# A change to a kernel

A Trainium2 kernel in raw Bass. Each change is traced through the code before it is run; then its result is given, and at the end why.

## The inputs

From the reference program:

~~~python
kernel_name = 'mk_adaln_d1_jaxref_r8_867e32'
_drawn_inputs = setup_inputs
def setup_inputs(seed: int=0):
    np.random.seed(seed)
    _w = jnp.asarray
    def _L0_attn_setup():
        import jax, jax.numpy as jnp
        import numpy as np
        import math
        D_MODEL = 128
        NUM_HEADS = 16
        D_K = D_MODEL // NUM_HEADS
        B, S = (2, 256)
        def _linear_weight(key, out_f, in_f):
            return jax.random.normal(key, (out_f, in_f), jnp.float32) * math.sqrt(2.0 / in_f)
        key = jax.random.key(seed)
        ks = jax.random.split(key, 5)
        x = jax.random.normal(ks[0], (B, S, D_MODEL), jnp.float32)
        return {'x': x, 'Wq': _linear_weight(ks[1], D_MODEL, D_MODEL), 'bq': jnp.zeros((D_MODEL,), jnp.float32), 'Wk': _linear_weight(ks[2], D_MODEL, D_MODEL), 'bk': jnp.zeros((D_MODEL,), jnp.float32), 'Wv': _linear_weight(ks[3], D_MODEL, D_MODEL), 'bv': jnp.zeros((D_MODEL,), jnp.float32), 'Wo': _linear_weight(ks[4], D_MODEL, D_MODEL), 'bo': jnp.zeros((D_MODEL,), jnp.float32)}
    _L0_attn_in = _L0_attn_setup()
    def _L0_ffn_setup():
        import jax, jax.numpy as jnp
        import numpy as np
        B, T, E = (2, 256, 128)
        NEXP, TOPK, INTER = (8, 2, 176)
        key = jax.random.key(seed)
        ks = jax.random.split(key, 5)
        s = 0.02
        return {'x': jax.random.normal(ks[0], (B, T, E), dtype=jnp.float32), 'gate_w': jax.random.normal(ks[1], (NEXP, E), dtype=jnp.float32) * s, 'wg': jax.random.normal(ks[2], (NEXP, INTER, E), dtype=jnp.float32) * s, 'wu': jax.random.normal(ks[3], (NEXP, INTER, E), dtype=jnp.float32) * s, 'wd': jax.random.normal(ks[4], (NEXP, E, INTER), dtype=jnp.float32) * s}
    _L0_ffn_in = _L0_ffn_setup()
    _L0_c = _w((lambda *s: np.random.randn(*s).astype(np.float32) * 0.05)(16, 128))
    _L0_wmod = _w((lambda *s: np.random.randn(*s).astype(np.float32) * 0.05)(128, 6 * 128) * 128 ** (-0.5))
    _d = {'L0_attn_x': _L0_attn_in['x'], 'L0_attn_Wq': _L0_attn_in['Wq'], 'L0_attn_bq': _L0_attn_in['bq'], 'L0_attn_Wk': _L0_attn_in['Wk'], 'L0_attn_bk': _L0_attn_in['bk'], 'L0_attn_Wv': _L0_attn_in['Wv'], 'L0_attn_bv': _L0_attn_in['bv'], 'L0_attn_Wo': _L0_attn_in['Wo'], 'L0_attn_bo': _L0_attn_in['bo'], 'L0_ffn_gate_w': _L0_ffn_in['gate_w'], 'L0_ffn_wg': _L0_ffn_in['wg'], 'L0_ffn_wu': _L0_ffn_in['wu'], 'L0_ffn_wd': _L0_ffn_in['wd'], 'L0_c': _L0_c, 'L0_wmod': _L0_wmod}
    _x0 = _d['L0_attn_x']
    _d['L0_attn_x'] = jax.random.normal(jax.random.fold_in(jax.random.key(seed), 1), (16, 512, 128), dtype=_x0.dtype)
    del _x0
    return _d
def setup_inputs(seed=0):
    import zlib
    import numpy as np
    out = dict(_drawn_inputs(seed))
    spreads = {'L0_attn_bq': (0.0, 0.687),
     'L0_attn_bk': (0.0, 0.8),
     'L0_attn_bv': (0.0, 0.1),
     'L0_attn_bo': (0.0, 0.327)}
    factors = {'L0_ffn_gate_w': 8.0, 'L0_ffn_wg': 8.0, 'L0_ffn_wu': 8.0, 'L0_ffn_wd': 8.0}
    for name, (base, spread) in spreads.items():
        noise = np.random.default_rng([zlib.crc32(name.encode()), seed]).standard_normal(out[name].shape)
        drawn = base * np.exp(spread * noise) if base else spread * noise
        out[name] = jnp.asarray(drawn.astype(out[name].dtype))
    for name, factor in factors.items():
        out[name] = (out[name] * factor).astype(out[name].dtype)
    return out
~~~

## The kernel

This version passes the check below. Parts that the changes do not touch are left out, as marked.

~~~python
import math
from contextlib import ExitStack
import concourse.bass as bass
import numpy as np
from concourse import mybir
F32 = mybir.dt.float32
BF16 = mybir.dt.bfloat16
I32 = mybir.dt.int32
U32 = mybir.dt.uint32
ALU = mybir.AluOpType
ACT = mybir.ActivationFunctionType
AX = mybir.AxisListType
P = 128
NB, S, D = 16, 512, 128
NH, DK = 16, 8
NE, INTER = 8, 176
QT = S // P
NT = NB * QT
HID = NE * INTER
NC = HID // P
HALF = INTER // 2
EPS = 1e-5
SCALE = 1.0 / math.sqrt(DK)
PAIRS = NH // 2
GROUP = 4
NG = NH // GROUP
NS = NB * NG
# ... lines 28 to 30 left out
VW = 32
STACK_DMAS = 18
# ... lines 33 to 39 stand in the diff
FULL = SBB * QT
REGION = FULL + 1
REGIONS = NE + 1
TILES = 2 * SBB * QT + NE
X_ROWS = NSB * REGIONS * REGION * P
XW = D + 2
BLANKS = 2 * NSB * NE
Y_ROWS = 2 * NB * S + BLANKS * P
# ... lines 48 to 61 stand in the diff
        return f(n)
    assert f(n + 4) - f(n + 2) == f(n + 2) - f(n)
# ... lines 64 to 72 left out
    before = i - TURN if i >= TURN else max(j for j in range(last + 1) if j % TURN == i % TURN) - last - 1
    return i % TURN, i - before
def along(eng, sem, f, q, d):
    v = f(q) if d is None else d * (f(q + 1) - f(q)) + f(q)
    if not isinstance(v, int) or v > 0:
        eng.wait_ge(sem, v)
# ... lines 79 to 82 left out
        step = {5: ("h2T", b - 2, NB), 9: ("score", b - 2, NB), 14: ("where", b - 2, NB)}.get(k)
    elif r == 0:
        step = ("shift", s + 1, NS)
    elif r == 1:
        step = ("o", s - 2, NS)
    else:
        step = {3: ("v", b + 1, NB), 6: ("hT", b + 2, NB), 7: ("oT", b - 1, NB), 10: ("y", b - 1, NB),
                11: ("x1", b - 1, NB), 14: ("q", b + 2, NB), 15: ("k", b + 2, NB)}.get(k)
# ... lines 91 to 96 left out
def adaln_block(nc, x, Wq, bq, Wk, bk, Wv, bv, Wo, bo, gate_w, wg, wu, wd, c, wmod,
                ident_c, tri_c, rank_c, slots_c, map_c, place_c, out):
    with ExitStack() as ctx:
        def sb(name, shape, dt=F32):
            return ctx.enter_context(nc.sbuf_tensor(name, shape, dt))
        def sem(name):
            return ctx.enter_context(nc.semaphore(name))
# ... lines 104 to 107 left out
        xs_d = nc.dram_tensor("xs_d", [X_ROWS, XW], F32, kind="Internal").ap()
        ys_d = nc.dram_tensor("ys_d", [Y_ROWS, D], F32, kind="Internal").ap()
        x1_d = nc.dram_tensor("x1_d", [NB, S, D], F32, kind="Internal").ap()
        ident = sb("ident", [P, P])
        identb = sb("identb", [P, P], BF16)
        tri = sb("tri", [P, P])
        ones = sb("ones", [P, P])
        blank = sb("blank", [P, XW - 1 + BLANKS])
        place = sb("place", [P, 2 * QT + BLANKS])
        maps = sb("maps", [1, MAP_N])
# ... lines 118 to 136 left out
        probs = sb("probs", [P, 2, GROUP, QT * S])
# ... lines 138 to 146 left out
        q_st = [[sb(f"q_st{i}_{side}", [P, PAIRS, S], BF16) for side in range(2)] for i in range(2)]
        k_st = [sb(f"k_st{i}", [P, PAIRS, S], BF16) for i in range(2)]
# ... lines 149 to 158 left out
        one = sb("one", [P, 1])
# ... lines 160 to 180 left out
        before = sb("before", [P, 2, NE])
        chosen_n = sb("chosen_n", [P, NE])
# ... lines 183 to 194 stand in the diff
        hid = [part(INTER) for _ in range(2)]
        hid_t = [part(2 * P)[0:HALF] for _ in range(2)]
        y_sum = [part(2 * S) for _ in range(2)]
# ... lines 198 to 220 stand in the diff
        misc_bf = misc.bitcast(BF16)
# ... lines 222 to 250 left out
        exps_done = sem("exps_done")
# ... lines 252 to 257 left out
        x1_stored = sem("x1_stored")
# ... lines 259 to 263 left out
        h2_ready = sem("h2_ready")
# ... lines 265 to 274 stand in the diff
        xt_taken = sem("xt_taken")
# ... lines 276 to 278 left out
        hidt_ready = sem("hidt_ready")
# ... lines 280 to 286 stand in the diff
        gates_loaded = sem("gates_loaded")
        last_loaded = [sem(f"last_loaded{i}") for i in range(SBB)]
# ... lines 289 to 292 left out
        SETUP_W, SETUP_GC, SETUP_MOD, SETUP_FFN = 0, 1, 2, 3
        FFN_GROUPS = ([(w, c0, min(4, NC - c0), P) for w in range(2) for c0 in range(0, NC, 4)]
# ... lines 295 to 300 stand in the diff
            def load_const(dst, src):
# ... lines 302 to 349 left out
            def load_x_r(n, d):
                wait(sp, misc_drained, lambda n: at["x1", n - 1] + 1 if n else 0, n, d)
                b = batch_of(n, d)
                sp.dma_start(x_r[:, :, :], x[b].rearrange("(t p) d -> p t d", p=P)).then_inc(xr_loaded, 16)
                sp.dma_start(prm_t[:, :], prm_d[b]).then_inc(xr_loaded, 16)
# ... lines 355 to 391 left out
            def store_x1(n, d):
                wait(sp, misc_drained, lambda n: at["x1", n] + 1, n, d)
                b = batch_of(n, d)
                sp.dma_start(x1_d[b].rearrange("(t p) d -> p t d", p=P), x1_s[:, :, :]).then_inc(x1_stored, 16)
            def load_row(n, d):
                wait(sp, route_step, lambda n: ROUTE_STEPS * (n - 1), n, d)
                b = batch_of(n, d)
                sp.dma_start(row[n % 2][:, :], row_d[bass.ds(b, 1), 0:ROW_G].to_broadcast([P, ROW_G])
                             ).then_inc(row_loaded[n % 2], 16)
            def batch(b, d=None):
                if b + 2 < NB:
                    load_x_a(b + 2, d)
                if 0 <= b < NB:
                    stack_shift(b, 1, d)
                if b + 1 < NB:
                    store_parts(1, b + 1, d)
                    load_stacks(b + 1, d)
                if 0 <= b - 1 < NB:
                    load_x_r(b - 1, d)
                if 0 <= b < NB:
                    stack_shift(b, 2, d)
                if 0 <= b < NB:
                    stack_shift(b, 3, d)
                if b + 1 < NB:
                    stack_shift(b + 1, 0, d)
                if 0 <= b - 1 < NB:
                    store_x1(b - 1, d)
                    load_row(b - 1, d)
                if b + 2 < NB:
                    store_parts(0, b + 2, d)
# ... lines 422 to 426 left out
            for i in range(NSB):
                for e in range(NE):
                    r0 = ((i * REGIONS + NE) * REGION + e) * P
                    n = (NSB + i) * NE + e
                    sp.dma_start(xs_d[r0:r0 + P, :], blank[:, n:n + XW]).then_inc(blank_stored, 16)
# ... lines 432 to 439 stand in the diff
                    skip_runtime_bounds_check_because="a place within its expert's region, or behind its last row")[1]
            def fill(i):
                for e in range(0, NE, 4):
                    n = NE * i + e
                    for j, r0 in enumerate(values(fill_row[:, n:n + 4], X_ROWS - P)):
                        sp.dma_start(xs_d[bass.ds(r0, P), :], blank[:, n + j:n + j + XW]).then_inc(filled, 16)
            def load_tile(m, q, d, row):
                along(sp, y_stored[m % SLOTS], lambda q: 16 * ((PAIR * q + m) // SLOTS), q, d)
                sp.dma_start(x_in[m % SLOTS], xs_d[bass.ds(row, P), :]).then_inc(x_loaded[m % SLOTS], 16)
# ... lines 449 to 453 left out
            def load_sums(j, q, d):
# ... lines 455 to 460 left out
                sp.dma_start(gate_l[j], row_d[bass.ds(b, 1), ROW_G:ROW_N].to_broadcast([P, D])).then_inc(sums_loaded[j], 16)
            def store_out(j, q, d):
                along(sp, sum_step[j], lambda q: 6 * (q - LAG + 1), q, d)
                n = 2 * (q - LAG) + j
                b = n if d is None else d * 2 + n
# ... lines 466 to 498 stand in the diff
                sp.dma_start(by_tile(x1_last[i]), x1_d[NB - SBB + i].rearrange("(t p) d -> p t d", p=P)
                             ).then_inc(last_loaded[i], 16)
            pair(NPAIR - 1)
            for m in range(SLOTS):
                sp.wait_ge(y_stored[m], 16 * NTILE // SLOTS)
# ... lines 504 to 515 left out
        def _(pe):
# ... lines 517 to 545 left out
            def misc_step(kind, n, g, d):
# ... lines 547 to 585 left out
                elif kind == "where":
# ... lines 587 to 592 left out
                    mm = pe.matmul(misc[:, 0:QT * NE], ones[:, :], before[:, 0:1, :].to_broadcast([P, QT, NE]),
                                   start=False, stop=True)
                mm.then_inc(misc_filled, 1)
            def misc_steps(b, k, end, d):
                step = misc_at(b, k, end)
                if step:
                    kind, n = step
                    if kind in ("shift", "o"):
# ... lines 601 to 608 stand in the diff
                    side, j = hh % 2, 2 * g + hh // 2
                    hs, gs, bs = hh ^ 1, (g + 2) % NG, b + (g + 2) // NG
                    side_s, js = hs % 2, 2 * gs + hs // 2
                    for t in range(QT):
                        if exps:
                            if hh == 0 and t == 0:
                                wait(pe, shift_stacked, lambda b: 64 * (NG * b + g + 1), b, d)
                            bank, ago = turn(QT * k + t)
# ... lines 617 to 628 left out
                    if 0 <= s - 1 < NS:
# ... lines 630 to 635 left out
                        for i in range(GROUP):
                            mm = pe.matmul(ps[VW * i:VW * (i + 1), PV_BANK, :], v_aug[bp % 2][:, hh, GROUP * gp + i, :],
                                           probs[:, gp % 2, i, S * hh:S * (hh + 1)], start=(hh == 0), stop=(hh == QT - 1))
# ... lines 639 to 644 stand in the diff
            for b in range(-1, FIRST):
                batch(b)
# ... lines 647 to 662 stand in the diff
                for i, w in enumerate((wg_t, wu_t)):
                    mm = pe.matmul(ps[:, GU_BANK + m % 2, INTER * i:INTER * (i + 1)], x_t[m % 2],
                                   w[:, :, :].rearrange("p c h -> p (c h)")[:, bass.ds(e * INTER, INTER)],
                                   start=True, stop=True)
# ... lines 667 to 675 stand in the diff
                along(pe, hidt_taken, lambda q: PAIR * q + m + 1, q, d)
                along(pe, y_taken, lambda q: PAIR * q + m - 1, q, d)
                for i in range(2):
                    mm = pe.matmul(ps[:, Y_BANK + m % 2, 0:D], hid_t[m % 2][:, P * i:P * (i + 1)],
# ... lines 680 to 682 left out
            def pair(q, d=None):
                experts = {}
                def read_experts(m, back=0):
                    place_q = slice(q - back, q - back + 1) if d is None else bass.ds(d + (q - back), 1)
                    experts.update(zip(range(m - back * PAIR, min(m + 4, PAIR) - back * PAIR), nc.values_load_multi_w_load_instructions(
                        tile_expert[:, place_q, m:m + 4].rearrange("p q m -> p (q m)"),
                        engines=[mybir.EngineType.PE], min_val=0, max_val=NE - 1,
                        skip_runtime_bounds_check_because="a count of at most NE experts, limited to NE - 1")[1]))
                if PAIR * q < NTILE:
# ... lines 692 to 701 stand in the diff
                        read_experts((PAIR - 2) // 4 * 4, 1)
                    if 0 <= i - 1 < NTILE:
# ... lines 704 to 713 stand in the diff
        def _(act):
# ... lines 715 to 719 left out
            bank = ps[:, SETUP_W % 2, :]
# ... lines 721 to 725 left out
            bank = ps[:, SETUP_GC % 2, :]
# ... lines 727 to 746 left out
            def misc_drain(kind, n, d):
# ... lines 748 to 761 left out
                elif kind == "y":
# ... lines 763 to 770 stand in the diff
                        if hh == 0 and t == 2 and 0 <= s - 2 < NS:
# ... lines 772 to 774 left out
                            act.copy(o_aug[g % 2][:, :], ps[:, PV_BANK, :]).then_inc(pv_taken, 1)
# ... lines 776 to 779 left out
                        step = misc_at(b, k, 0)
                        if t == 1 and step and step[0] == "h2T":
                            misc_drain(*step, d)
                    if k == 13 and 0 <= b - 2 < NB:
                        wait(act, route_step, lambda b: ROUTE_STEPS * (b - 2) + 13, b, d)
                        act.activation(odds[:, 0, :], top[:, 3, :], ACT.Exp).then_inc(odds_ready, 1)
                    if 2 <= k < 2 + QT and b + 2 < NB:
                        normalise(b + 2, d, [k - 2])
# ... lines 788 to 793 stand in the diff
            misc_drain("k", 0, None)
            for b in range(-1, FIRST):
                batch(b)
# ... lines 797 to 811 stand in the diff
                        act.activation(silu[m % 2], ps[:, GU_BANK + m % 2, 0:INTER], ACT.Silu).then_inc(silu_done, 1)
                    if 0 <= i - 2 < NTILE:
                        along(act, y_ready, lambda q: PAIR * q + m - 1, q, d)
# ... lines 815 to 825 stand in the diff
        def _(dve):
            steps = [0]
            def settled(ins):
                steps[0] += 1
                ins.then_inc(dve_step, 1)
                dve.wait_ge(dve_step, steps[0])
# ... lines 832 to 963 left out
            def norm_step(i, n, d):
# ... lines 965 to 969 left out
                else:
# ... lines 971 to 977 left out
                    elif i % 3 == 0:
                        ins = dve.tensor_tensor(t, t, v, ALU.mult)
                    else:
                        ins = dve.scalar_tensor_tensor(y, t, 1.5, y, ALU.add, ALU.mult)
# ... lines 982 to 984 left out
            NORM_AT = [54 + i for i in range(LN_STEPS)]
            ROUTER_AT = ([BATCH_TILES + 38 + i for i in range(14)]
                         + [BATCH_TILES + 58 + i for i in range(13)])
            def later_steps(b, spot, d):
                for lag in (1, 2, 3):
                    n, place = b - lag, BATCH_TILES * (lag - 1) + spot
                    if 0 <= n < NB:
                        if place in NORM_AT:
# ... lines 993 to 1000 stand in the diff
                    for t in range(QT):
# ... lines 1002 to 1009 left out
                        if looks:
                            hs = hh ^ 1
                            wait(dve, scores_ready, lambda b: 16 * (NG * b + g + 2) + 4 * hh + t + 1, b, d)
                            bank = turn(QT * (GROUP * ((g + 2) % NG) + hh) + t)[0]
# ... lines 1014 to 1023 left out
                    if looks and hh == GROUP - 1:
# ... lines 1025 to 1029 left out
                        dve.tensor_scalar(high, m, -1.0, None, ALU.mult).then_inc(shift_high, 1)
                        wait(dve, shift_high, lambda b: NG * b + g + 3, b, d)
                        dve.scalar_tensor_tensor(low, m, -1.0, high, ALU.mult, ALU.subtract).then_inc(shift_ready, 1)
                    step = misc_at(b, k, 1)
                    if step and step[0] in ("shift", "o"):
# ... lines 1035 to 1086 stand in the diff
            def sum_part(j, i, q, d):
                op, half = divmod(i, 2)
# ... lines 1089 to 1094 left out
                if op == 0:
                    ins = dve.tensor_tensor(y, y, y_sum[j][:, S + half * S // 2:S + (half + 1) * S // 2], ALU.add)
                elif op == 1:
                    ins = gated(y, gate_l[j])
                else:
                    ins = dve.tensor_tensor(y, y, x1_l[j][:, own], ALU.add)
                ins.then_inc(sum_step[j], 1)
            SUM_AT = [PAIR - 8, PAIR - 7]
            def pair(q, d=None):
                for m in range(PAIR):
                    i = PAIR * q + m
# ... lines 1106 to 1124 stand in the diff
            pair(NPAIR)
            dve.wait_ge(gates_loaded, 16)
            for i in range(SBB):
                y = y_last[i][:, 0:S]
                dve.wait_ge(last_loaded[i], 48)
                dve.tensor_tensor(y, y, y_last[i][:, S:2 * S], ALU.add).then_inc(last_step, 1)
# ... lines 1131 to 1135 left out
        def _(pool):
# ... lines 1137 to 1163 left out
            def second_norm(n, d):
                rstd, nmr = (ln2[:, v, :].unsqueeze(2).to_broadcast([P, QT, D]) for v in (1, 2))
                scale, shift_by = (row[n % 2][:, c0:c0 + D].unsqueeze(1).to_broadcast([P, QT, D]) for c0 in (ROW_C, ROW_S))
                to, again = (h2[n % 2][:, v, :, 0:D] for v in range(2))
                wait(pool, row_loaded[n % 2], lambda n: 16 * (n // 2 + 1), n, d)
                wait(pool, route_step, lambda n: ROUTE_STEPS * n, n, d)
                wait(pool, ln_step, lambda n: LN_STEPS * (n + 1), n, d)
                pool.tensor_tensor(to, x1_s[:, :, :], rstd, ALU.mult).then_inc(ln2_step, 1)
                wait(pool, ln2_step, lambda n: 3 * n + 1, n, d)
                pool.tensor_tensor(to, to, nmr, ALU.add).then_inc(ln2_step, 1)
                wait(pool, ln2_step, lambda n: 3 * n + 2, n, d)
                pool.tensor_tensor(to, to, scale, ALU.mult).then_inc(ln2_step, 1)
# ... lines 1176 to 1185 stand in the diff
                if 0 <= b - 2 < NB:
                    second_norm(b - 2, d)
                if 0 <= b - 3 < NB:
                    scatter(b - 3, d)
                if b + 2 < NB:
                    split("q", b + 2, d)
                    split("k", b + 2, d)
            split("q", 0, None)
            split("k", 0, None)
            for b in range(-1, FIRST):
                batch(b)
# ... lines 1197 to 1214 stand in the diff
def shape_constants():
# ... lines 1216 to 1218 left out
    slots = np.zeros((NB, 2 + NE), f32)
# ... lines 1220 to 1229 stand in the diff
            "rank_c": np.ascontiguousarray(rank), "slots_c": slots, "map_c": maps.astype(f32)[None, :], "place_c": place.astype(f32)}
# ... lines 1231 to 1242 left out
~~~

## The check

Each version is built for the chip and then run in the instruction-level simulator with its race detector on. The run must end, and the outputs must be finite and agree with the reference within bounds. A version can fail by a data race, a semaphore race, a deadlock, NaN or inf, wrong values, a read of memory that it has not written, or a refusal by the build. The simulator fills memory that was never written with NaN and refuses most reads of bytes that still belong to an earlier tile.

## Change 1, to the kernel above

~~~diff
--- before.py
+++ after.py
@@ -33,7 +33,7 @@
 PRM = 12
 RSTD, NMR, CA, SA, GA, GABO = 0, 4, 8, 9, 10, 11
 ST_BANK, S_BANK, PV_BANK, MISC_BANK = 0, 3, 6, 7
-XT_BANK, GU_BANK, HT_BANK, Y_BANK = 0, 2, 4, 6
+XT_BANK, GU_BANK, HT_BANK, Y_BANK = 0, 1, 3, 4
 TURN = 3
 SBB = 8
 NSB = NB // SBB
@@ -48,14 +48,18 @@
 NTILE = NSB * TILES
 PAIR = 2 * TILES // SBB
 NPAIR = NTILE // PAIR
-SLOTS = 9
-AHEAD = 4
+SLOTS = 18
+AHEAD = 7
 LAG = SBB // 2
 PADDED = -(-PAIR // 4) * 4
 ROW_C, ROW_S, ROW_KEEP, ROW_AT, ROW_BASE, ROW_G = (sum((D, D, 1, 1, NE)[:i]) for i in range(6))
 ROW_N = ROW_G + D
-MAP_TILE, MAP_TRI, MAP_THR, MAP_BASE, MAP_FILL, MAP_N = (sum((TILES, NE * NE, FULL, NTILE, NSB * NE)[:i]) for i in range(6))
+MAP_TILE, MAP_TRI, MAP_THR, MAP_FILL, MAP_N = (sum((TILES, NE * NE, FULL, NSB * NE)[:i]) for i in range(5))
+MAP_STEPS = 14
 ROOT_SEED = float(0x5F3759DF)
+LATE = [(NB, k) for k in range(GROUP, NH)] + [(NB + 1, k) for k in range(NH)] + [(NB + 2, k) for k in range(2)]
+LATE_PAIRS = 2
+MAP_BURST = 3
 LN_STEPS, ROUTE_STEPS = 12, 25
 def lin(f, n, d):
     if d is None:
@@ -183,12 +187,13 @@
         chosen_all = sb("chosen_all", [P, NB, NE])
         rows_f = sb("rows_f", [P, 2 * QT])
         rows_o = sb("rows_o", [P, 2 * QT], U32)
-        spare = probs[:, :, :, :].rearrange("p a b s -> p (a b s)")
-        taken = [0]
-        def part(n):
-            taken[0] += n
-            return spare[:, taken[0] - n:taken[0]]
-        x_in = [part(XW) for _ in range(SLOTS)]
+        def parts(area):
+            taken = [0]
+            def part(n):
+                taken[0] += n
+                return area[:, taken[0] - n:taken[0]]
+            return part
+        part = parts(probs[:, :, :, :].rearrange("p a b s -> p (a b s)"))
         y_out = [part(D) for _ in range(SLOTS)]
         x_t = [part(P) for _ in range(2)]
         silu = [part(INTER) for _ in range(2)]
@@ -198,23 +203,24 @@
         x1_l = [part(S) for _ in range(2)]
         gate_l = [part(D) for _ in range(2)]
         gate_last = part(SBB * D)
-        y_last = [q_st[i // 4][i // 2 % 2][:, :, :].rearrange("p j s -> p (j s)").bitcast(F32)[:, 2 * S * (i % 2):2 * S * (i % 2 + 1)]
-                  for i in range(SBB)]
-        x1_last = [k_st[i // 4][:, :, :].rearrange("p j s -> p (j s)").bitcast(F32)[:, S * (i % 4):S * (i % 4 + 1)]
-                   for i in range(SBB)]
-        counts = part(NSB * NE).rearrange("p (s e) -> p s e", e=NE)
-        needs = part(NSB * NE * FULL)[0:1]
-        need = part(NSB * NE)[0:1]
-        uptos = part(NSB * NE * NE)[0:1]
-        upto = part(NSB * NE)[0:1]
-        done = part(NSB * TILES * NE)[0:1]
-        owner = part(NTILE)[0:1]
-        start = part(NTILE + PADDED)[0:1]
-        taken[0] += -taken[0] % 4
-        first_row = part(8)[0:1].bitcast(I32)
+        x1_last = [part(S) for _ in range(SBB)]
+        y_last = [part(2 * S) for _ in range(SBB // 2)]
+        def stack(st):
+            return st[:, :, :].rearrange("p j s -> p (j s)").bitcast(F32)
+        x_in = [stack((q_st[0][0], k_st[0])[i % 2])[:, XW * (i // 2):XW * (i // 2 + 1)] for i in range(SLOTS)]
+        part = parts(stack(q_st[0][1]))
         tile_row = part(NPAIR * PADDED)[0:1].bitcast(I32).rearrange("p (q m) -> p q m", m=PADDED)
         tile_expert = part(NPAIR * PADDED)[0:1].bitcast(I32).rearrange("p (q m) -> p q m", m=PADDED)
         fill_row = part(NSB * NE)[0:1].bitcast(I32)
+        counts = part(NE)
+        needs = part(NE * FULL)[0:1].rearrange("p (e k) -> p e k", k=FULL)
+        need = part(NE)[0:1]
+        uptos = part(NE * NE)[0:1].rearrange("p (e f) -> p e f", f=NE)
+        upto = part(NE)[0:1]
+        done = part(TILES * NE)[0:1].rearrange("p (i e) -> p i e", e=NE)
+        owner = part(TILES)[0:1]
+        start = part(TILES)[0:1]
+        y_last = y_last + [stack(q_st[1][i // 2])[:, 2 * S * (i % 2):2 * S * (i % 2 + 1)] for i in range(SBB - len(y_last))]
         gone = sb("gone", [P, 1])
         ps = ctx.enter_context(nc.psum_tensor("ps", [P, 8, S], F32))
         misc = ps[:, MISC_BANK, :]
@@ -265,10 +271,10 @@
         route_step = sem("route_step")
         odds_ready = sem("odds_ready")
         scattered = sem("scattered")
-        counts_ready = sem("counts_ready")
         counts_summed = sem("counts_summed")
-        map_ready = sem("map_ready")
+        map_step = sem("map_step")
         filled = sem("filled")
+        gone_step = sem("gone_step")
         x_loaded = [sem(f"x_loaded{i}") for i in range(SLOTS)]
         y_stored = [sem(f"y_stored{i}") for i in range(SLOTS)]
         xt_ready = sem("xt_ready")
@@ -280,7 +286,6 @@
         hidt_taken = sem("hidt_taken")
         y_ready = sem("y_ready")
         y_taken = sem("y_taken")
-        gone_step = sem("gone_step")
         sums_loaded = [sem(f"sums_loaded{i}") for i in range(2)]
         sum_step = [sem(f"sum_step{i}") for i in range(2)]
         out_stored = [sem(f"out_stored{i}") for i in range(2)]
@@ -295,6 +300,7 @@
                       + [(2, c0, 4, HALF) for c0 in range(0, 2 * NE, 4)])
         N_SETUP = SETUP_FFN + len(FFN_GROUPS)
         FIRST, LOOP = 4, (NB - 6) // 2
+        MAP_AT, COUNT_BANK = 9, S_BANK
         block = ctx.enter_context(nc.Block())
         @block.sync
         def _(sp):
@@ -432,8 +438,10 @@
             with sp.Fori(0, LOOP) as d:
                 batch(FIRST, d)
                 batch(FIRST + 1, d)
-            for b in range(FIRST + 2 * LOOP, NB + 3):
+            for b in range(FIRST + 2 * LOOP, NB):
                 batch(b)
+            load_x_r(NB - 1, None)
+            load_row(NB - 1, None)
             def values(table, high):
                 return nc.values_load_multi_w_load_instructions(
                     table, engines=[mybir.EngineType.SP], min_val=0, max_val=high,
@@ -466,33 +474,42 @@
                 sp.dma_start(out[b].rearrange("(t p) d -> p t d", p=P), by_tile(y_sum[j][:, 0:S])).then_inc(out_stored[j], 16)
             def pair(q, d=None):
                 for m in range(PAIR):
-                    if m % 4 == 0:
-                        place_q = slice(q, q + 1) if d is None else bass.ds(d + q, 1)
-                        rows = values(tile_row[:, place_q, m:m + 4].rearrange("p q m -> p (q m)"), X_ROWS - P)
+                    ahead, on = (m + AHEAD) % PAIR, (m + AHEAD) // PAIR
+                    if PAIR * q + m + AHEAD < NTILE:
+                        if m == 0 or ahead % 4 == 0:
+                            rows = rows_of(q + on, ahead // 4 * 4, d)
+                        load_tile(m + AHEAD, q, d, rows[ahead % 4])
+                    if (q, m) == STORE_X1_AT:
+                        store_x1(NB - 1, None)
                     if q >= LAG and m in LOAD_AT:
                         load_sums(LOAD_AT.index(m), q, d)
-                    if PAIR * q + m + AHEAD < NTILE:
-                        load_tile(m + AHEAD, q, d, rows[m % 4])
                     if q >= LAG and m >= PAIR - 2:
                         store_out(m - (PAIR - 2), q, d)
+            def rows_of(q, m, d):
+                place_q = slice(q, q + 1) if d is None else bass.ds(d + q, 1)
+                return values(tile_row[:, place_q, m:m + 4].rearrange("p q m -> p (q m)"), X_ROWS - P)
             LOAD_AT = [SLOTS - AHEAD, SLOTS - AHEAD + 1]
-            sp.wait_ge(map_ready, 1)
-            fill(0)
-            rows = values(first_row[:, 0:4], X_ROWS - P) + values(first_row[:, 4:8], X_ROWS - P)
+            STORE_X1_AT = divmod(LATE.index((NB, 11)) + 2, PAIR)
+            def open_superblock(i):
+                sp.wait_ge(map_step, MAP_STEPS * (i + 1))
+                fill(i)
+                sp.wait_ge(scattered, 16 * 2 * QT * SBB * (i + 1))
+                sp.wait_ge(filled, 16 * NE * (i + 1))
             sp.wait_ge(blank_stored, 16 * NSB * NE)
-            sp.wait_ge(scattered, 16 * 2 * NT)
-            sp.wait_ge(filled, 16 * NE)
+            open_superblock(0)
             for m in range(AHEAD):
-                load_tile(m, 0, None, rows[m])
-            for i in range(1, NSB):
-                fill(i)
-            pair(0)
-            sp.wait_ge(filled, 16 * NSB * NE)
-            with sp.Fori(0, LAG - 1) as d:
-                pair(1, d)
+                if m % 4 == 0:
+                    rows = rows_of(0, m, None)
+                load_tile(m, 0, None, rows[m % 4])
+            for q in range(LATE_PAIRS):
+                pair(q)
+            open_superblock(1)
+            with sp.Fori(0, LAG - LATE_PAIRS) as d:
+                pair(LATE_PAIRS, d)
             pair(LAG)
             with sp.Fori(0, NPAIR - LAG - 2) as d:
                 pair(LAG + 1, d)
+            sp.wait_ge(x1_stored, 16 * NB)
             sp.dma_start(gate_last.rearrange("p (b d) -> p b d", d=D),
                          row_d[NB - SBB:NB, ROW_G:ROW_N].unsqueeze(0).to_broadcast([P, SBB, D])).then_inc(gates_loaded, 16)
             for i in range(SBB):
@@ -601,8 +618,7 @@
                         misc_step(kind, n // NG, n % NG, d)
                     else:
                         misc_step(kind, n, 0, d)
-            def batch(b, d=None):
-                for k in range(NH):
+            def slot(b, k, d=None):
                     g, hh = divmod(k, GROUP)
                     s = NG * b + g
                     exps, looks = 0 <= s < NS, 0 <= s + 2 < NS
@@ -639,6 +655,12 @@
                         if hh == QT - 1:
                             mm.then_inc(pv_ready, 1)
                     misc_steps(b, k, 1, d)
+            def batch(b, d=None):
+                for k in range(NH):
+                    slot(b, k, d)
+            def count_tokens(i, bank):
+                pe.wait_ge(map_step, MAP_STEPS * i + 1)
+                pe.matmul(ps[0:1, bank, 0:NE], ones[:, 0:1], counts, start=True, stop=True).then_inc(counts_summed, 1)
             misc_step("hT", 0, 0, None)
             misc_step("q", 0, 0, None)
             misc_step("k", 0, 0, None)
@@ -647,16 +669,20 @@
             with pe.Fori(0, LOOP) as d:
                 batch(FIRST, d)
                 batch(FIRST + 1, d)
-            for b in range(FIRST + 2 * LOOP, NB + 3):
+            for b in range(FIRST + 2 * LOOP, NB - 1):
                 batch(b)
-            pe.wait_ge(counts_ready, 1)
-            pe.matmul(ps[0:1, 0, 0:NSB * NE], ones[:, 0:1], counts.rearrange("p s e -> p (s e)"), start=True, stop=True
-                      ).then_inc(counts_summed, 1)
-            pe.wait_ge(map_ready, 1)
+            for k in range(NH):
+                slot(NB - 1, k)
+                if k == MAP_AT:
+                    count_tokens(0, COUNT_BANK)
+            for k in range(GROUP):
+                slot(NB, k)
+            pe.wait_ge(map_step, MAP_STEPS)
+            pe.wait_ge(exps_done, QT * NH * NB)
             def turn_rows(m, q, d):
                 along(pe, x_loaded[m % SLOTS], lambda q: 16 * ((PAIR * q + m) // SLOTS + 1), q, d)
-                along(pe, xt_taken, lambda q: PAIR * q + m - 1, q, d)
-                pe.transpose(ps[:, XT_BANK + m % 2, 0:P], x_in[m % SLOTS][:, 0:D], ident[:, :]).then_inc(xt_ready, 1)
+                along(pe, xt_taken, lambda q: PAIR * q + m, q, d)
+                pe.transpose(ps[:, XT_BANK, 0:P], x_in[m % SLOTS][:, 0:D], ident[:, :]).then_inc(xt_ready, 1)
             def up(m, q, d, e):
                 along(pe, xt_taken, lambda q: PAIR * q + m + 1, q, d)
                 along(pe, hid_ready, lambda q: PAIR * q + m - 1, q, d)
@@ -667,9 +693,9 @@
                 mm.then_inc(gu_ready, 1)
             def turn_hidden(m, q, d):
                 along(pe, hid_ready, lambda q: PAIR * q + m + 1, q, d)
-                along(pe, hidt_taken, lambda q: PAIR * q + m - 1, q, d)
+                along(pe, hidt_taken, lambda q: PAIR * q + m, q, d)
                 for i in range(2):
-                    mm = pe.transpose(ps[0:HALF, HT_BANK + m % 2, P * i:P * (i + 1)], hid[m % 2][:, HALF * i:HALF * (i + 1)],
+                    mm = pe.transpose(ps[0:HALF, HT_BANK, P * i:P * (i + 1)], hid[m % 2][:, HALF * i:HALF * (i + 1)],
                                       ident[:, :])
                 mm.then_inc(hidt_ready, 1)
             def down(m, q, d, e):
@@ -692,10 +718,11 @@
                     read_experts(0)
                 for m in range(PAIR):
                     i = PAIR * q + m
+                    if i < NTILE:
+                        up(m, q, d, experts[m])
                     if i + 1 < NTILE:
                         turn_rows(m + 1, q, d)
                     if i < NTILE:
-                        up(m, q, d, experts[m])
                         if m % 4 == 2 and m + 2 < PAIR:
                             read_experts(m + 2)
                     if m == 0 and i:
@@ -704,10 +731,18 @@
                         turn_hidden(m - 1, q, d)
                     if 0 <= i - 2 < NTILE:
                         down(m - 2, q, d, experts[m - 2])
+                    if i < len(LATE):
+                        slot(*LATE[i])
+                    elif i == len(LATE):
+                        count_tokens(NSB - 1, MISC_BANK)
             turn_rows(0, 0, None)
-            pair(0)
-            with pe.Fori(0, NPAIR - 2) as d:
-                pair(1, d)
+            for q in range(LATE_PAIRS):
+                pair(q)
+            with pe.Fori(0, LAG - LATE_PAIRS) as d:
+                pair(LATE_PAIRS, d)
+            pe.wait_ge(map_step, MAP_STEPS * NSB)
+            with pe.Fori(0, NPAIR - LAG - 1) as d:
+                pair(LAG, d)
             pair(NPAIR - 1)
             pair(NPAIR)
         @block.scalar
@@ -763,8 +798,7 @@
                     wait(act, xr_loaded, lambda n: 32 * (n + 1), n, d)
                     ins = act.activation(z[:, :], misc, ACT.Identity, scale=prm_t[:, GA:GA + 1], bias=prm_t[:, GABO:GABO + 1])
                 ins.then_inc(misc_drained, 1)
-            def batch(b, d=None):
-                for k in range(NH):
+            def slot(b, k, d=None):
                     g, hh = divmod(k, GROUP)
                     s = NG * b + g
                     for t in range(QT):
@@ -788,6 +822,9 @@
                     step = misc_at(b, k, 1)
                     if step and step[0] in ("hT", "q", "k", "v", "oT", "y"):
                         misc_drain(*step, d)
+            def batch(b, d=None):
+                for k in range(NH):
+                    slot(b, k, d)
             normalise(0, None, range(QT))
             misc_drain("hT", 0, None)
             misc_drain("q", 0, None)
@@ -797,15 +834,17 @@
             with act.Fori(0, LOOP) as d:
                 batch(FIRST, d)
                 batch(FIRST + 1, d)
-            for b in range(FIRST + 2 * LOOP, NB + 3):
+            for b in range(FIRST + 2 * LOOP, NB):
                 batch(b)
+            for k in range(GROUP):
+                slot(NB, k)
             def pair(q, d=None):
                 for m in range(PAIR):
                     i = PAIR * q + m
                     if i + 1 < NTILE:
                         along(act, xt_ready, lambda q: PAIR * q + m + 2, q, d)
                         along(act, gu_ready, lambda q: PAIR * q + m, q, d)
-                        act.copy(x_t[(m + 1) % 2], ps[:, XT_BANK + (m + 1) % 2, 0:P]).then_inc(xt_taken, 1)
+                        act.copy(x_t[(m + 1) % 2], ps[:, XT_BANK, 0:P]).then_inc(xt_taken, 1)
                     if i < NTILE:
                         along(act, gu_ready, lambda q: PAIR * q + m + 1, q, d)
                         along(act, hid_ready, lambda q: PAIR * q + m - 1, q, d)
@@ -815,11 +854,14 @@
                         along(act, y_stored[(m - 2) % SLOTS], lambda q: 16 * ((PAIR * q + m - 2) // SLOTS), q, d)
                         act.activation(y_out[(m - 2) % SLOTS], ps[:, Y_BANK + m % 2, 0:D], ACT.Identity,
                                        scale=x_in[(m - 2) % SLOTS][:, D:D + 1]).then_inc(y_taken, 1)
+                    if i < len(LATE):
+                        slot(*LATE[i])
             act.wait_ge(xt_ready, 1)
             act.copy(x_t[0], ps[:, XT_BANK, 0:P]).then_inc(xt_taken, 1)
-            pair(0)
-            with act.Fori(0, NPAIR - 2) as d:
-                pair(1, d)
+            for q in range(LATE_PAIRS):
+                pair(q)
+            with act.Fori(0, NPAIR - LATE_PAIRS - 1) as d:
+                pair(LATE_PAIRS, d)
             pair(NPAIR - 1)
             pair(NPAIR)
         @block.vector
@@ -993,8 +1035,7 @@
                             norm_step(NORM_AT.index(place), n, d)
                         if place in ROUTER_AT:
                             router_step(ROUTER_AT.index(place), n, d)
-            def batch(b, d=None):
-                for k in range(NH):
+            def slot(b, k, d=None):
                     g, hh = divmod(k, GROUP)
                     s = NG * b + g
                     looks = 0 <= s + 2 < NS
@@ -1035,52 +1076,66 @@
                         misc_drain(step[0], step[1] // NG, step[1] % NG, d)
                     elif step and step[0] == "x1":
                         misc_drain(step[0], step[1], 0, d)
+            def batch(b, d=None):
+                for k in range(NH):
+                    slot(b, k, d)
+            def make_map(s, i, bank):
+                count = ps[0:1, bank, 0:NE]
+                if i == 0:
+                    dve.wait_ge(route_step, ROUTE_STEPS * SBB * (s + 1))
+                    ins = dve.tensor_reduce(counts, chosen_all[:, SBB * s:SBB * (s + 1), :].rearrange("p b e -> p e b"), AX.X, ALU.add)
+                else:
+                    dve.wait_ge(map_step, MAP_STEPS * s + i)
+                if i == 1:
+                    dve.wait_ge(counts_summed, s + 1)
+                    ins = dve.tensor_tensor(needs, count.unsqueeze(2).to_broadcast([1, NE, FULL]),
+                                            maps[:, MAP_THR:MAP_FILL].unsqueeze(1).to_broadcast([1, NE, FULL]), ALU.is_gt)
+                elif i == 2:
+                    ins = dve.tensor_reduce(need, needs, AX.X, ALU.add)
+                elif i == 3:
+                    ins = dve.tensor_tensor(uptos, need.unsqueeze(1).to_broadcast([1, NE, NE]),
+                                            maps[:, MAP_TRI:MAP_THR].rearrange("p (e f) -> p e f", f=NE), ALU.mult)
+                elif i == 4:
+                    ins = dve.tensor_reduce(upto, uptos, AX.X, ALU.add)
+                elif i == 5:
+                    ins = dve.tensor_tensor(done, upto.unsqueeze(1).to_broadcast([1, TILES, NE]),
+                                            maps[:, MAP_TILE:MAP_TRI].unsqueeze(2).to_broadcast([1, TILES, NE]), ALU.is_le)
+                elif i == 6:
+                    ins = dve.tensor_reduce(owner, done, AX.X, ALU.add)
+                elif i == 7:
+                    ins = dve.tensor_tensor(done, done, need.unsqueeze(1).to_broadcast([1, TILES, NE]), ALU.mult)
+                elif i == 8:
+                    ins = dve.tensor_reduce(start, done, AX.X, ALU.add)
+                elif i == 9:
+                    ins = dve.tensor_tensor(start, maps[:, MAP_TILE:MAP_TRI], start, ALU.subtract)
+                elif i == 10:
+                    ins = dve.scalar_tensor_tensor(start, owner, float(REGION), start, ALU.mult, ALU.add)
+                elif i in (11, 12):
+                    table, v, ops = ((tile_row, start, (float(s * REGIONS * REGION), float(P), ALU.add, ALU.mult)),
+                                     (tile_expert, owner, (float(NE - 1), None, ALU.min)))[i - 11]
+                    ins = dve.tensor_scalar(table[:, LAG * s:LAG * (s + 1), 0:PAIR], v.rearrange("p (q m) -> p q m", m=PAIR), *ops)
+                elif i == 13:
+                    ins = dve.tensor_tensor(fill_row[:, NE * s:NE * (s + 1)], count,
+                                            maps[:, MAP_FILL + NE * s:MAP_FILL + NE * (s + 1)], ALU.add)
+                ins.then_inc(map_step, 1)
             for b in range(-1, FIRST):
                 batch(b)
             with dve.Fori(0, LOOP) as d:
                 batch(FIRST, d)
                 batch(FIRST + 1, d)
-            for b in range(FIRST + 2 * LOOP, NB + 3):
+            for b in range(FIRST + 2 * LOOP, NB - 1):
                 batch(b)
-            dve.wait_ge(route_step, ROUTE_STEPS * NB)
-            dve.tensor_reduce(counts, chosen_all[:, :, :].rearrange("p (s b) e -> p s e b", b=SBB), AX.X, ALU.add).then_inc(counts_ready, 1)
-            dve.wait_ge(counts_summed, 1)
-            count = ps[0:1, 0, 0:NSB * NE]
-            settled(dve.tensor_tensor(needs.rearrange("p (r k) -> p r k", k=FULL),
-                                      count.unsqueeze(2).to_broadcast([1, NSB * NE, FULL]),
-                                      maps[:, MAP_THR:MAP_THR + FULL].unsqueeze(1).to_broadcast([1, NSB * NE, FULL]), ALU.is_gt))
-            settled(dve.tensor_reduce(need, needs.rearrange("p (r k) -> p r k", k=FULL), AX.X, ALU.add))
-            by_expert = need.rearrange("p (s e) -> p s e", e=NE)
-            for i in range(NSB):
-                ins = dve.tensor_tensor(uptos.rearrange("p (s e f) -> p s e f", e=NE, f=NE)[:, i],
-                                        by_expert[:, i:i + 1, :].to_broadcast([1, NE, NE]),
-                                        maps[:, MAP_TRI:MAP_THR].rearrange("p (e f) -> p e f", f=NE), ALU.mult)
-            settled(ins)
-            settled(dve.tensor_reduce(upto, uptos.rearrange("p (r f) -> p r f", f=NE), AX.X, ALU.add))
-            done_of = done.rearrange("p (s i e) -> p s i e", i=TILES, e=NE)
-            for i in range(NSB):
-                ins = dve.tensor_tensor(done_of[:, i], upto[:, NE * i:NE * (i + 1)].unsqueeze(1).to_broadcast([1, TILES, NE]),
-                                        maps[:, MAP_TILE:MAP_TRI].unsqueeze(2).to_broadcast([1, TILES, NE]), ALU.is_le)
-            settled(ins)
-            settled(dve.tensor_reduce(owner, done.rearrange("p (i e) -> p i e", e=NE), AX.X, ALU.add))
-            for i in range(NSB):
-                ins = dve.tensor_tensor(done_of[:, i], done_of[:, i],
-                                        by_expert[:, i:i + 1, :].to_broadcast([1, TILES, NE]), ALU.mult)
-            settled(ins)
-            dve.memset(start[:, NTILE:], 0.0)
-            settled(dve.tensor_reduce(start[:, 0:NTILE], done.rearrange("p (i e) -> p i e", e=NE), AX.X, ALU.add))
-            rows = start[:, 0:NTILE]
-            settled(dve.tensor_tensor(rows, maps[:, MAP_BASE:MAP_FILL], rows, ALU.subtract))
-            settled(dve.scalar_tensor_tensor(rows, owner, float(REGION), rows, ALU.mult, ALU.add))
-            dve.tensor_scalar(first_row, start[:, 0:8], float(P), None, ALU.mult)
-            dve.tensor_scalar(tile_row[:, :, 0:PAIR], start[:, AHEAD:AHEAD + NTILE].rearrange("p (q m) -> p q m", m=PAIR),
-                              float(P), None, ALU.mult)
-            dve.tensor_scalar(tile_expert[:, :, 0:PAIR], owner.rearrange("p (q m) -> p q m", m=PAIR), float(NE - 1), None, ALU.min)
-            for table in (tile_row, tile_expert):
-                if PADDED > PAIR:
-                    dve.memset(table[:, :, PAIR:], 0)
-            settled(dve.tensor_tensor(fill_row, count, maps[:, MAP_FILL:MAP_N], ALU.add))
-            dve.tensor_scalar(gone[:, :], one[:, :], 1.0, None, ALU.mult).then_inc(map_ready, 1)
+            for k in range(NH):
+                slot(NB - 1, k)
+                if k == MAP_AT:
+                    for table in (tile_row, tile_expert):
+                        settled(dve.memset(table[:, :, :], 0))
+                    make_map(0, 0, COUNT_BANK)
+                for i in range(1 + MAP_BURST * (k - MAP_AT - 1), 1 + MAP_BURST * (k - MAP_AT)):
+                    if 0 < i < MAP_STEPS:
+                        make_map(0, i, COUNT_BANK)
+            for k in range(GROUP):
+                slot(NB, k)
             def gated(y, gate):
                 y, n = y.rearrange("p (t d) -> p t d", d=D), y.shape[1] // D
                 return dve.tensor_tensor(y, y, gate.unsqueeze(1).to_broadcast([P, n, D]), ALU.mult)
@@ -1106,19 +1161,28 @@
                     if 0 <= i - 1 < NTILE:
                         along(dve, hidt_ready, lambda q: PAIR * q + m, q, d)
                         along(dve, y_ready, lambda q: PAIR * q + m - 2, q, d)
-                        dve.tensor_copy(hid_t[(m - 1) % 2], ps[0:HALF, HT_BANK + (m - 1) % 2, 0:2 * P]).then_inc(hidt_taken, 1)
+                        dve.tensor_copy(hid_t[(m - 1) % 2], ps[0:HALF, HT_BANK, 0:2 * P]).then_inc(hidt_taken, 1)
                     if i < NTILE:
                         along(dve, silu_done, lambda q: PAIR * q + m + 1, q, d)
                         along(dve, hidt_ready, lambda q: PAIR * q + m - 1, q, d)
                         dve.tensor_tensor(hid[m % 2], silu[m % 2], ps[:, GU_BANK + m % 2, INTER:2 * INTER], ALU.mult
                                           ).then_inc(hid_ready, 1)
+                    late = i - len(LATE)
+                    if late < 0:
+                        slot(*LATE[i])
+                    elif late == 0:
+                        make_map(NSB - 1, 0, MISC_BANK)
+                    elif q < LATE_PAIRS:
+                        for step in range(1 + MAP_BURST * (late - 1), min(1 + MAP_BURST * late, MAP_STEPS)):
+                            make_map(NSB - 1, step, MISC_BANK)
                     if LAG <= q < NPAIR:
                         for j in range(2):
                             if 0 <= m - SUM_AT[j] < 6:
                                 sum_part(j, m - SUM_AT[j], q, d)
-            pair(0)
-            with dve.Fori(0, LAG - 1) as d:
-                pair(1, d)
+            for q in range(LATE_PAIRS):
+                pair(q)
+            with dve.Fori(0, LAG - LATE_PAIRS) as d:
+                pair(LATE_PAIRS, d)
             with dve.Fori(0, NPAIR - LAG - 1) as d:
                 pair(LAG, d)
             pair(NPAIR - 1)
@@ -1176,10 +1240,10 @@
                 wait(pool, ln2_step, lambda n: 3 * n + 3, n, d)
                 pool.tensor_tensor(again, to, shift_by, ALU.add)
                 pool.tensor_tensor(to, to, shift_by, ALU.add).then_inc(h2_ready, 1)
-            def scatter(n, d):
+            def scatter(n, d, choices=range(2 * QT)):
                 if n == NB - 1:
                     pool.wait_ge(route_step, ROUTE_STEPS * NB)
-                for v in range(2 * QT):
+                for v in choices:
                     pool.indirect_dma_start(xs_d, bass.IndirectOffsetOnAxis(ap=rows_o[:, v:v + 1], axis=0),
                                             h2[n % 2][:, v // QT, v % QT, :], None).then_inc(scattered, 16)
             def batch(b, d=None):
@@ -1197,18 +1261,30 @@
             with pool.Fori(0, LOOP) as d:
                 batch(FIRST, d)
                 batch(FIRST + 1, d)
-            for b in range(FIRST + 2 * LOOP, NB + 3):
+            for b in range(FIRST + 2 * LOOP, NB + 1):
                 batch(b)
             def pair(q, d=None):
                 for m in range(PAIR):
-                    along(pool, gone_step, lambda q: PAIR * q + m, q, d)
-                    along(pool, y_taken, lambda q: PAIR * q + m + 1, q, d)
-                    pool.tensor_tensor(gone[:, :], one[:, :], one[:, :], ALU.mult).then_inc(gone_step, 1)
+                    i = PAIR * q + m
+                    if i == NORM_AT:
+                        second_norm(NB - 1, None)
+                    for n, first in ((NB - 2, NORM_AT + 2), (NB - 1, len(LATE))):
+                        if 0 <= i - first < 2 * QT:
+                            scatter(n, None, [i - first])
+                    if d is None:
+                        pool.wait_ge(y_taken, i + 1)
+                    else:
+                        along(pool, gone_step, lambda q: PAIR * (q - LATE_PAIRS) + m + 1, q, d)
+                        along(pool, y_taken, lambda q: PAIR * q + m + 1, q, d)
+                        pool.tensor_tensor(gone[:, :], one[:, :], one[:, :], ALU.mult).then_inc(gone_step, 1)
                     pool.indirect_dma_start(ys_d, bass.IndirectOffsetOnAxis(ap=x_in[m % SLOTS][:, D + 1:XW].bitcast(U32), axis=0),
                                             y_out[m % SLOTS], None).then_inc(y_stored[m % SLOTS], 16)
-            pair(0)
-            with pool.Fori(0, NPAIR - 2) as d:
-                pair(1, d)
+            NORM_AT = LATE.index((NB + 1, 0)) - 2
+            for q in range(LATE_PAIRS):
+                pair(q)
+            pool.tensor_tensor(gone[:, :], one[:, :], one[:, :], ALU.mult).then_inc(gone_step, 1)
+            with pool.Fori(0, NPAIR - LATE_PAIRS - 1) as d:
+                pair(LATE_PAIRS, d)
             pair(NPAIR - 1)
 _INS = ["L0_attn_x", "L0_attn_Wq", "L0_attn_bq", "L0_attn_Wk", "L0_attn_bk", "L0_attn_Wv", "L0_attn_bv",
         "L0_attn_Wo", "L0_attn_bo", "L0_ffn_gate_w", "L0_ffn_wg", "L0_ffn_wu", "L0_ffn_wd", "L0_c", "L0_wmod"]
@@ -1220,10 +1296,8 @@
     slots[:, 0] = (batches + 1) % SBB != 0
     slots[:, 1] = batches * S
     slots[:, 2:] = ((batches // SBB)[:, None] * REGIONS + np.arange(NE)[None, :]) * REGION * P
-    tiles = np.arange(NTILE)
     regions = (np.arange(NSB)[:, None] * REGIONS + np.arange(NE)[None, :]).reshape(-1) * REGION * P
-    maps = np.concatenate([np.arange(TILES), np.tril(np.ones((NE, NE))).reshape(-1), np.arange(FULL) * P,
-                           tiles // TILES * REGIONS * REGION + tiles % TILES, regions])
+    maps = np.concatenate([np.arange(TILES), np.tril(np.ones((NE, NE))).reshape(-1), np.arange(FULL) * P, regions])
     place = np.arange(P)[:, None] + np.concatenate([np.arange(QT) * P, NB * S + np.arange(QT) * P,
                                                     2 * NB * S + np.arange(BLANKS) * P])[None, :]
     return {"ident_c": np.eye(P, dtype=f32), "tri_c": np.triu(np.ones((P, P), f32), 1),
~~~

### Trace

1. The diff, in order.
- Constants: banks become XT 0, GU 1/2, HT 3, Y 4/5. `SLOTS` = 18, `AHEAD` = 7, `MAP_STEPS` = 14. `LATE` lists (16,4..15), (17,0..15), (18,0..1), `LATE_PAIRS` = 2, `MAP_BURST` = 3. `MAP_BASE` is dropped.
- Buffers: `x_in` moves to `q_st[0][0]`/`k_st[0]`, map tables to `q_st[0][1]`; half of `y_last` is in `q_st[1]`, the rest are in `probs`.
- Semaphores: `map_step` replaces `counts_ready`/`map_ready`.
- SP: batches stop at 15. `load_x_r(15)`, `load_row(15)`, `store_x1(15)` are placed by hand, and `open_superblock(0/1)` is added.
- PE, ACT and DVE: attention `slot`s run inside expert pairs; `count_tokens` and `make_map` run per superblock; XT and HT have a single buffer.
- Pool: `second_norm(15)`, `scatter(14)` and `scatter(15)` go inside `pair`; `gone` is used only in loop pairs and once before the loop.
- Host constants: `maps` shrinks.

2. Sizes. `TILES` = 72, `NTILE` = 144, `PAIR` = 18, `NPAIR` = 8, `PADDED` = 20, `len(LATE)` = 12+16+2 = 30. `probs` holds 2*4*2048 = 16384 words. Parts: y_out 2304, x_t 256, silu 352, hid 352, hid_t 512, y_sum 2048, x1_l 1024, gate_l 256, gate_last 1024, x1_last 4096, y_last 4096, in all 16320. That fits by 64 words. `q_st[0][1]` has 2048 words and takes 160+160+16+8+256+8+64+8+576+72+72 = 1400. `x_in` takes 9*130 = 1170 per stack. All fit.

3. Can the tables at (15,9) overwrite live stacks? Batch 14 uses index 0. Its last scores are issued by PE before slot (15,0), and DVE has passed `scores_ready` waits of batch 15 (k 0..7) before the memset. MATMULs complete in program order by the Trainium skill (TensorE page), so the old readers are finished. SP loads `x_in` only after `map_step` 14. Ordered.

4. Count bank 3 at (15,9). Looks need s+2 < 64, so they end at k = 7. PE waits `map_step` >= 1, which DVE raises after its own reads of bank 3. DVE runs steps 1-3, 4-6, 7-9, 10-12 and 13 after k = 10..14. PE waits 14, and `exps_done` 1024, before `turn_rows(0,0)`, so banks 0-5 are free. Banks 6 and 7 stay with the late slots.

5. Does single buffering of XT or HT stall? For tile t, `turn_rows` waits `xt_taken` >= t, and `up` of t-1 stands before it and needs the same count. ACT's copy of t waits `xt_ready` t+1 and `gu_ready` t-1. Both are met. `turn_hidden(t)` at PE step t+1 waits `hidt_taken` >= t, raised by DVE at its step t, before its slot. No cycle.

6. SP rows. Pair 0, m = 0: ahead 7, rows from 4, index 3. m = 1: ahead 8, reload. m = 9: ahead 16, from 16 (padded to 20). m = 11: ahead 0 of q+1, reload. `load_tile` of 25 reuses slot 7 and waits `y_stored[7]` >= 16. In pair 7 the static guard stops at tile 143. In pair 1 the reads reach only q = 2, inside superblock 0's table. Good.

7. Do the late SP moves deadlock? `load_row(15)` waits `route_step` 350, whose last step is at (16,1) (place 134 = 128+6), before any pair. `store_x1(15)` stands at index 7+2 = 9, pair 0; DVE's x1 drain is at i = 7 and its tiles are loaded already. It clears.

8. Map of superblock 1. Routing of batch 15 ends at (18,1), i = 29. `make_map(1,0)` is at i = 30, PE counts at i = 30, and bursts at i = 31..35 give steps 1..13. i = 35 is the last of pair 1, so all 14 steps are issued outside the loop. PE waits 28 before q = 4.

9. Pool. `NORM_AT` = 12-2 = 10. `second_norm(15)` waits `ln_step` 192 (DVE i = 12) and `route_step` 375 (i = 13). Tile stores pause meanwhile, but 18 output slots and loads already issued carry the other engines past it. `scatter(14)` takes i = 12..19. `scatter(15)` starts at `len(LATE)` = 30 and takes choices 0..7 at i = 30..37.

10. Pairs 0 and 1 end at i = 35, so choices 6 and 7 fall at i = 36 and 37. Those belong to `pair(LATE_PAIRS, d)` inside `with pool.Fori(0, NPAIR - LATE_PAIRS - 1)`, 5 trips. There `i = PAIR * q + m` uses the static q = 2, and the test `if 0 <= i - first < 2 * QT` does not look at `d`. The two scatters are therefore part of the loop body and run for d = 0, 1, 2, 3, 4. The other engines escape this: `i < len(LATE)` is false from 36, and DVE has `q < LATE_PAIRS`.

11. Trip d = 0 supplies the needed total: 16*8*16 = 2048, which `open_superblock(1)` waits for. Tile 36 was already loaded (up to 42), so choice 7 is reached without deadlock. Could a later trip's increments meet that wait? Trip 1 needs y of tile 53, whose load comes after SP passed the wait, so that count is clean.

12. Do the repeats do harm? Each writes choice 6 or 7 rows of batch 15 into superblock 1 of `xs_d`, with unchanged `h2[1]` and `rows_o`: the same bytes. Nobody waits on `scattered` beyond 2048. SP's `load_tile` reads superblock 1 rows from tile 72 on. Trip 1's scatters (near tile 54) are unordered with those loads, and trips 2, 3 and 4 (near tiles 72, 90, 108) are issued amid them. The loads sit on SP's queue and the scatters on Pool's. The Trainium skill's DMA page says nothing orders DMAs except a wait on the completion semaphore. `y_stored` counts different DMAs, and its increment is not a wait on the scatter's. So a write and reads of the same DRAM bytes are unordered.

13. `gone_step`: one increment before the loop, and q = 2, m = 0 waits 1; later waits run to 18*5 = 90, met by the body. Fine. Is the first `scattered` wait (1024) ambiguous, with later batches scattered too? The single `rows_o` suggests that routing waits for the previous scatter, but the router lines are left out, so nothing rests on it.

14. Weighing. Map, banks, space and waits hold. The one fault is the repeated scatter in Pool's loop, certain to be issued and unordered with SP's loads of `xs_d`. Values would be unchanged, so it can only show as a race. The doubt is whether the detector sees an indirect write at its actual rows. A data race on `xs_d` is the forecast.

Verdict before the run: it fails with a data race (chance of passing: 30 in 100).

### Result

The version failed with a data race.

~~~text
RaceCondition: Single-core race (core 0)
WRITE(xs_d) without proper synchronization with prior op READ(xs_d) that updates x_loaded6 to 80, but this WRITE only waited on x_loaded6 >= 64. Both are SDMA packets (numbered per (queue, engine) ring, over the whole run, in the order their producers registered them): prior is packets on HWDGE queue of SP (qSPDynamicHW) engines 0,1,2,3,4,5,6,7,8,9,10,11,12,13,14,15 (#817 on engine 0); current is packet #202 on SWDGE queue 0 (qPoolDynamic) engine 0: different DMA queues, and nothing but a waited semaphore orders packets across queues. Remedy: wait the earlier DMA's semaphore before issuing the [cut]
Prior Instruction I-1384 :  SP DMACopy out=[dt.float32@q_st0_0_set+390:[[2048, 128], [1, 130]], R64[SP_bcreg0_lo:SP_bcreg0_hi]] in=[dt.float32@xs_d_set:R[SP_tmp_1382][[130, 128], [1, 130]], R64[SP_bcreg0_lo:SP_bcreg0_hi]] queue=qSPDynamicHW mode=Copy oob_is_err=True cce_op=AluOpType.bypass single_packet=False ant_dge_precooked=True  update:S[x_loaded6]+=16
Current Instruction I-16673 :  PL DMACopy out=[dt.float32@xs_d_set:[[130, 76032], [1, 130]]] in=[dt.float32@h2_1_set+780:[[1040, 128], [1, 130]], dt.uint32@rows_o_set+6:[[8, 128], [1, 1]], R[Pool_last_index_16671]] queue=qPoolDynamic mode=Copy oob_is_err=True cce_op=AluOpType.bypass single_packet=False ant_dge_precooked=False  update:S[scattered]+=16
~~~

## Trying a fix

Steps 10 and 12 found this. The current DMA is choice 6 (`rows_o+6`, `h2_1`) of batch 15, repeated by Pool's loop; its reach of `x_loaded6` >= 64 places it in trip 2. The prior `xs_d` read, raising `x_loaded6` to 80, is SP's load of tile 78.

~~~diff
--- before.py
+++ after.py
@@ -1270,5 +1270,5 @@
                         second_norm(NB - 1, None)
                     for n, first in ((NB - 2, NORM_AT + 2), (NB - 1, len(LATE))):
-                        if 0 <= i - first < 2 * QT:
+                        if d is None and 0 <= i - first < 2 * QT:
                             scatter(n, None, [i - first])
                     if d is None:
@@ -1284,4 +1284,5 @@
                 pair(q)
             pool.tensor_tensor(gone[:, :], one[:, :], one[:, :], ALU.mult).then_inc(gone_step, 1)
+            scatter(NB - 1, None, range(PAIR * LATE_PAIRS - len(LATE), 2 * QT))
             with pool.Fori(0, NPAIR - LATE_PAIRS - 1) as d:
                 pair(LATE_PAIRS, d)
~~~

Choices 0 to 5 stay at i = 30 to 35, and 6 and 7 follow once, before the loop. `scattered` ends at 2048, all awaited by `open_superblock(1)` before superblock 1 is read. SP has loaded through tile 42, so Pool reaches them without deadlock. `load_sums` still starts after the stores through tile 71 were awaited. The remaining risk is a fault past tile 72, where the stopped run never looked, or in left-out lines. Chance of passing: 84 in 100.

The patched version passed the check.

The pass confirms that the repeats in Pool's loop were the fault and that no second one was hidden behind them in the simulator; nothing was run on a chip. The patch cures it: all eight choices are issued once, and the only wait in the added call is the `route_step` wait that `scatter(NB - 1, ...)` always carries. It gives up the one-per-tile spacing of choices 6 and 7, which now follow each other ahead of tile 36's store. Unrolling Pool's pair 2, with `gone_step` recounted, would keep that spacing.

## Why change 1 failed

A wait on a completion count covers the DMAs counted in it, but no DMA issued after them. The Trainium skill's DMA page says that nothing else orders DMAs on different queues. Before the change, every scatter was issued in a batch, and SP waited for `scattered` to reach `16 * 2 * NT` before its first tile load, so no write to these rows could follow.

On a chip (not run) each repeat writes bytes already there, from unchanged `h2[1]` and `rows_o`, so values should not change; the checker objects to the missing order.

The trace in hindsight. Step 10 decided it, by carrying i past 35 into the Pool loop; step 12 supplied the unordered `xs_d` loads. Step 10 holds, and so does step 12 for the trip that the message names. Step 12 is too broad on trip 1: SP's load of tile 73, and each load after it, waits for the store of the tile 18 before it. Pool issued those stores after both scatters of trip 1. Each of the 16 engines raises `y_stored` by a strongly ordered write, which lands only after that engine's earlier writes, so the full count covers these scatters too. Trips 2 to 4 are issued when loads of superblock 1 may be in flight, and no wait by Pool covers those loads. The result settles step 14's doubt: the detector does see the indirect write, although the message lists its target as all 76032 rows. Step 13's remark about `rows_o` was a guess on left-out lines, marked as such, and the verdict did not use it. The pass of the patched version bears out step 14's view that this was the one fault.

To carry over. When one-off work is placed by a static index inside a function that a hardware loop also traces, check that none of its indices falls in the loop body as traced, or guard it by the trip. An index that does fall there repeats in every trip, and the later runs may lie beyond the waits that covered the first.
